# A change to a kernel

A Trainium2 kernel in raw Bass. Each change is traced through the code before it is run; then its result is given, and at the end why.

## The inputs

The reference program's inputs, by name, type and shape:

~~~text
L0_attn_hidden_state: float32 [8, 256, 128]
L0_attn_attention_mask: int32 [4, 256]
L0_attn_w_q: float32 [128, 128]
L0_attn_w_k: float32 [128, 128]
L0_attn_w_v: float32 [128, 128]
L0_attn_w_o: float32 [128, 128]
L0_ffn_ln1_g: float32 [128]
L0_ffn_ln1_b: float32 [128]
L0_ffn_attn_w: float32 [128, 128]
L0_ffn_ln2_g: float32 [128]
L0_ffn_ln2_b: float32 [128]
L0_ffn_gate_w: float32 [8, 128]
L0_ffn_gate_proj: float32 [8, 512, 128]
L0_ffn_up_proj: float32 [8, 512, 128]
L0_ffn_down_proj: float32 [8, 128, 512]
~~~

## The kernel

This version passes the check below. Parts that the changes do not touch are left out, as marked.

~~~python
from contextlib import ExitStack
import concourse.bass as bass
from concourse import mybir
P = 128
F32 = mybir.dt.float32
BF16 = mybir.dt.bfloat16
U32 = mybir.dt.uint32
I32 = mybir.dt.int32
ALU = mybir.AluOpType
ACT = mybir.ActivationFunctionType
AX = mybir.AxisListType
EPS = 1e-5
# ... lines 13 to 18 left out
EXPERTS = 8
# ... lines 20 to 22 left out
ROW = 132
C_IDENT, C_UPPER, C_ONES, C_IOTA, C_REGION, C_DEST = 0, 128, 256, 384, 400, 416
C_LOWER, C_STEP, C_TILE, C_PAD, C_SHARE, C_END = 424, 488, 504, 544, 676, 684
# ... lines 26 to 41 left out
def block_kernel(nc, x, wqk, wv, wo, attn_w, gate_w, norms, gate_up, down, consts, out):
    NB, S, D = x.shape
    QT = S // P
    NT = NB * QT
    TOKENS = NB * S
    INTER = down.shape[1] // EXPERTS
    IC = INTER // P
    REGION = TOKENS + P
    TILES = -(-(TOP * TOKENS + EXPERTS * (P - 1)) // P)
# ... lines 51 to 57 stand in the diff
    ys = nc.dram_tensor("routed_results", [TOP * TOKENS, D], F32, kind="Internal").ap()
    ctx = ExitStack()
    with ctx:
        def sb(name, shape, dt=F32):
            return ctx.enter_context(nc.sbuf_tensor(name, shape, dt))
        def bank(name):
            return ctx.enter_context(nc.psum_tensor(name, [P, 512], F32))
        def sem(name):
            return ctx.enter_context(nc.semaphore(name))
        cst = sb("cst", [P, C_END])
        ident = cst[:, C_IDENT:C_IDENT + P]
        iota8 = cst[:, C_IOTA:C_IOTA + 16].rearrange("p (t e) -> p t e", e=EXPERTS)
        region_base = cst[:, C_REGION:C_REGION + 16]
        ident_b = sb("ident_b", [P, P], BF16)
# ... lines 72 to 78 stand in the diff
        wqk_sb = sb("wqk_sb", [P, 2, P])
        wv_sb = sb("wv_sb", [P, P])
        wo_sb = sb("wo_sb", [P, P])
        attn_w_sb = sb("attn_w_sb", [P, P])
        gate_w_sb = sb("gate_w_sb", [P, EXPERTS])
        norms_sb = sb("norms_sb", [P, 4])
        x_sb = sb("x_sb", [P, NT, D])
        x2_sb = sb("x2_sb", [P, NT, D])
        h_sb = sb("h_sb", [P, NT, D])
# ... lines 88 to 92 left out
        xn = sb("xn", [P, QT, D])
        xnT = sb("xnT", [P, 2, S])
        parts = sb("parts", [P, 2, 2, PARTS, S], BF16)
        rest1 = sb("rest1", [P, 2, S])
        stacks = sb("stacks", [P, 2, 2, HEADS, S], BF16)
        q_stack, k_stack = stacks[:, 0], stacks[:, 1]
        neg_max = sb("neg_max", [P, 2, QT, HEADS])
        shift = sb("shift", [P, 2, QT, SHIFT_ROWS, HD], BF16)
        shiftT = sb("shiftT", [16, 2, S], BF16)
        v_aug = sb("v_aug", [P, 2, QT, HEADS, 32])
        probs = sb("probs", [P, 8, QT, S])
        u_sb = sb("u_sb", [P, 4, S])
# ... lines 105 to 111 stand in the diff
        y_r = sb("y_r", [P, QT])
        y_nb = sb("y_nb", [P, QT])
        yn = sb("yn", [P, QT, D])
        z_st = sb("z_st", [P, QT, 6])
        z_mv = sb("z_mv", [P, QT, 2])
        z_ve = sb("z_ve", [P, 2, QT])
        z_r = sb("z_r", [P, 2, QT])
        z_nb = sb("z_nb", [P, QT])
        z = sb("z", [P, QT, D])
        zn = sb("zn", [P, QT, D])
        znT = sb("znT", [P, S])
        h_st = sb("h_st", [P, QT, 6])
        h_mv = sb("h_mv", [P, QT, 2])
# ... lines 125 to 127 left out
        rows = sb("rows", [P, 2, QT, TOP, ROW])
        tT = sb("tT", [P, S])
# ... lines 130 to 135 left out
        before = sb("before", [P, 2, EXPERTS], BF16)
        gap = sb("gap", [P, QT])
        gap_e = sb("gap_e", [P, QT])
# ... lines 139 to 143 left out
        cnt = sb("cnt", [P, EXPERTS])
# ... lines 145 to 156 left out
        pad_at = sb("pad_at", [P, EXPERTS], I32)
        rows_in = sb("rows_in", [P, RING, ROW])
# ... lines 159 to 164 left out
        res = sb("res", [P, RING, D])
        room = stacks[:, :, :, :, :].rearrange("p w a h s -> p (w a h s)").bitcast(F32)
        ya = room[:, 0:TOP * NT * D].rearrange("p (c t d) -> p c t d", c=TOP, d=D)
        o1 = on = room[:, TOP * NT * D:(TOP + 1) * NT * D].rearrange("p (t d) -> p t d", d=D)
        o2 = x3 = room[:, (TOP + 1) * NT * D:(TOP + 2) * NT * D].rearrange("p (t d) -> p t d", d=D)
# ... lines 170 to 176 left out
        ps_max, ps_exp, ps_pv, ps_a, ps_c, ps_d = ps[0:2], ps[2:4], ps[4], ps[5], ps[6], ps[7]
        ps_gate, ps_up, ps_rT, ps_res = ps[0:2], ps[2:4], ps[4:6], ps[6:8]
        s_cst, s_wqk, s_wvo, s_wffn = sem("consts_in"), sem("wqk_in"), sem("small_weights_in"), sem("ffn_weights_in")
        s_xin = [sem("x_in_0"), sem("x_in_1"), sem("x_in_rest")]
        s_const_b, s_stack_ones, s_vzero, s_rows0 = sem("bf16_consts"), sem("stack_ones"), sem("v_ones"), sem("rows_cleared")
        s_xst, s_xmv, s_xve, s_xr = sem("x_stats"), sem("x_mean_var"), sem("x_var_eps"), sem("x_rstd")
        s_half = sem("exponents_ready")
        s_xnb, s_xnow, s_ynb, s_znb, s_hnb = sem("x_bias"), sem("x_scales_at_hand"), sem("y_bias"), sem("z_bias"), sem("h_bias")
        s_xn, s_xnT_ps, s_xnT = sem("x_normed"), sem("xT_in_psum"), sem("xT_in_sbuf")
        s_qk_ps, s_hi, s_rest, s_mid, s_lo = sem("qk_in_psum"), sem("high_part"), sem("rest_after_high"), sem("middle_part"), sem("low_part")
        s_parts = [sem("parts_in_dram_0"), sem("parts_in_dram_1")]
        s_stack = [[sem(f"stack_in_{p}{f}") for f in range(2)] for p in range(2)]
        s_v_ps, s_v = sem("v_in_psum"), sem("v_in_sbuf")
        s_smax_ps, s_smax = sem("max_scores_in_psum"), sem("max_found")
        s_sh_hi, s_sh, s_shT_ps, s_shT = sem("shift_high"), sem("shift_low"), sem("shiftT_in_psum"), sem("shiftT_in_sbuf")
        s_shin = [sem("shift_rows_in_0"), sem("shift_rows_in_1")]
# ... lines 193 to 199 stand in the diff
        s_hst, s_hmv, s_hve, s_hr, s_hn = sem("h_stats"), sem("h_mean_var"), sem("h_var_eps"), sem("h_rstd"), sem("h_normed")
        s_tT_ps, s_tT, s_lg_ps, s_lg = sem("tT_in_psum"), sem("tT_in_sbuf"), sem("logits_in_psum"), sem("logits_in_sbuf")
        s_top, s_idx, s_oh, s_chb, s_inb, s_bef = sem("top_values"), sem("top_indices"), sem("one_hots"), sem("chosen_bf16"), sem("batch_counted"), sem("counts_before")
        s_gap, s_gape, s_gaps, s_w0, s_w1 = sem("logit_gap"), sem("gap_exp"), sem("gap_sum"), sem("weight_0"), sem("weight_1")
        s_pl_ps, s_pl, s_slot = sem("places_in_psum"), sem("chosen_places_in_sbuf"), sem("slots_ready")
# ... lines 205 to 211 stand in the diff
        s_res_ps, s_aux, s_res = sem("result_in_psum"), sem("weight_and_destination"), sem("result_ready")
        s_ysc = [sem(f"results_scattered_{i}") for i in range(RING)]
        s_ya = [sem("results_in_0"), sem("results_in_1")]
        s_o1, s_o2, s_ost, s_omv, s_ove, s_or, s_on, s_x3 = (sem("h_plus_first"), sem("ffn_out"), sem("ffn_stats"), sem("ffn_mean_var"),
                                                            sem("ffn_var_eps"), sem("ffn_rstd"), sem("ffn_normed"), sem("x3_ready"))
        s_onb, s_out = sem("ffn_bias"), sem("out_written")
        block = ctx.enter_context(nc.Block())
# ... lines 219 to 223 left out
        def tile_at(b, t):
            return at(b.n * QT + t)
        def scattered(b):
            return SCATTER * (b.pair + 1) + 16 * b.parity
        def wait(eng, s, value, own=False):
            if not isinstance(value, int) or value > 0:
                eng.wait_ge(s, value)
                if own and not isinstance(value, int):
                    eng.nop(nofuse=True)
        def pipeline(eng, step):
# ... lines 234 to 236 left out
            with eng.Fori(0, (NB - 4) // 2) as i:
                step(Batch(i * 2 + 2, 0, i + 1), a=True, m=True, e=True, c=True, d=True)
                step(Batch(i * 2 + 3, 1, i + 1), a=True, m=True, e=True, c=True, d=True)
            step(fixed(NB - 2), a=False, m=True, e=True, c=True, d=True)
            step(fixed(NB - 1), a=False, m=False, e=True, c=True, d=True)
            step(fixed(NB), a=False, m=False, e=False, c=True, d=True)
            step(fixed(NB + 1), a=False, m=False, e=False, c=False, d=True)
        def max_turn(s, m, e, h):
# ... lines 245 to 250 stand in the diff
            with eng.Fori(1, TILES // RING - 1) as i:
                for slot in range(RING):
                    body(Tile(i * RING + slot, slot, i))
            for n in range(TILES - RING, TILES):
                body(fixed_tile(n), last=n == TILES - 1)
        def units(eng, body):
            with eng.Fori(0, NB // 4) as i:
                for slot in range(2):
                    body(Tile(i * 2 + slot, slot, i))
        def at(n, k=1):
            return slice(n, n + k) if isinstance(n, int) else bass.ds(n, k)
        @block.sync
        def _(sp):
            sp.dma_start(x_sb[:, 0:QT, :], x[0].rearrange("(t p) d -> p t d", p=P)).then_inc(s_xin[0], 16)
            sp.dma_start(cst[:, :], consts).then_inc(s_cst, 16)
            sp.dma_start(wqk_sb[:, :, :], wqk).then_inc(s_wqk, 16)
            sp.dma_start(x_sb[:, QT:2 * QT, :], x[1].rearrange("(t p) d -> p t d", p=P)).then_inc(s_xin[1], 16)
            sp.dma_start(wv_sb[:, :], wv).then_inc(s_wvo, 16)
            sp.dma_start(wo_sb[:, :], wo).then_inc(s_wvo, 16)
            sp.dma_start(attn_w_sb[:, :], attn_w).then_inc(s_wvo, 16)
            sp.dma_start(gate_w_sb[:, :], gate_w).then_inc(s_wvo, 16)
            sp.dma_start(norms_sb[:, :], norms).then_inc(s_wvo, 16)
            sp.dma_start(x_sb[:, 2 * QT:NT, :], x[2:NB].rearrange("b (t p) d -> p (b t) d", p=P)).then_inc(s_xin[2], 16)
            def send_parts(b):
                wait(sp, s_lo, b.n + 1, own=True)
                for f in range(2):
                    sp.dma_start(parts_dram[b.parity, f].rearrange("w i c t -> c (w i) t"),
                                 parts[64 * f:64 * f + 64, b.parity].rearrange("c w i t -> c (w i) t")).then_inc(s_parts[f], 16)
            def stack(b, f, between=lambda: None):
                wait(sp, s_parts[f], 16 * (b.n + 1), own=True)
                wait(sp, s_sexp_ps, (b.n - 2) * HEADS + HD * f + HD, own=True)
                k_parts = parts_dram[b.parity, f, 1].rearrange("i (d s) t -> (i d) (s t)", s=HD)
                sp.dma_start(k_stack[0:STACK, b.parity, HD * f:HD * f + HD, :],
                             k_parts.unsqueeze(0).to_broadcast([PARTS, PARTS * HD, HD * S])).then_inc(s_stack[b.parity][f], 16)
                for i in range(PARTS):
# ... lines 286 to 288 left out
                    sp.dma_start(q_stack[24 * i:24 * i + 24, b.parity, HD * f:HD * f + HD, :],
                                 q_part.unsqueeze(0).to_broadcast([PARTS, HD, HD * S])).then_inc(s_stack[b.parity][f], 16)
            def shift_rows(b, f):
                wait(sp, s_shT, 2 * b.n + f + 1, own=True)
                sp.dma_start(q_stack[STACK:STACK + SHIFT_ROWS, b.parity, HD * f:HD * f + HD, :], shiftT[:, f, :]
                             ).then_inc(s_shin[f], 16)
            def step(s, a, m, e, c, d, first=False):
# ... lines 296 to 302 left out
                if e:
                    shift_rows(s, 1)
                    for w_sb, w in ((gate_up_sb, gate_up), (down_sb, down)):
                        share = w.shape[1] // NB
                        cols = slice(s.n * share, s.n * share + share) if isinstance(s.n, int) else bass.ds(s.n * share, share)
                        sp.dma_start(w_sb[:, cols], w[:, cols]).then_inc(s_wffn, 16)
                if a:
                    send_parts(s.plus(2))
                    stack(s.plus(2), 0, between=lambda: shift_rows(s.plus(1), 0))
                elif m:
                    shift_rows(s.plus(1), 0)
                if a:
# ... lines 315 to 327 stand in the diff
                wait(sp, s_aux, t.n - RING + 1, own=True)
                sp.dma_start(rows_in[:, t.slot, :], xs[bass.ds(row, P), :]).then_inc(s_rin[t.slot], 16)
            tiles(sp, load_rows)
            for s_ in s_ysc:
                sp.wait_ge(s_, TILES // RING * 16)
            ys_v = ys.rearrange("(c t p) d -> p c t d", c=TOP, p=P)
            out_v = out.rearrange("b (t p) d -> p (b t) d", p=P)
            def load(n):
                for c in range(TOP):
                    sp.dma_start(ya[:, c, n * UT:n * UT + UT, :], ys_v[:, c, n * UT:n * UT + UT, :]).then_inc(s_ya[n % 2], 16)
            def store(u):
                for k in range(2):
                    wait(sp, s_x3, 2 * u.n + k + 1, own=True)
                    tiles_ = at(u.n * UT + k * QT, QT)
                    sp.dma_start(out_v[:, tiles_, :], x3[:, tiles_, :]).then_inc(s_out, 16)
            for n in range(NB // 2):
                if n >= 2:
                    sp.wait_ge(s_onb, n - 1)
                load(n)
            units(sp, store)
            sp.wait_ge(s_out, 16 * NB)
        @block.tensor
        def _(pe):
# ... lines 351 to 363 left out
            def project_qk(b):
                wait(pe, s_xnT, b.n + 1)
                for w in range(2):
                    last = nc.tensor.matmul(ps_a[:, w * S:w * S + S], wqk_sb[:, w, :], xnT[:, b.parity, :], start=True, stop=True)
# ... lines 368 to 373 left out
            def max_scores(b, h):
# ... lines 375 to 377 left out
                for t in range(QT):
                    last = nc.tensor.matmul(ps_max[h % 2][:, t * S:t * S + S], q_stack[0:STACK, b.parity, h, t * P:t * P + P],
                                            k_stack[0:STACK, b.parity, h, :], start=True, stop=True)
                last.then_inc(s_smax_ps, 1)
            def exp_scores(b, h):
# ... lines 383 to 385 left out
                for t in range(QT):
                    last = nc.tensor.matmul(ps_exp[h % 2][:, t * S:t * S + S], k_stack[:, b.parity, h, t * P:t * P + P],
                                            q_stack[:, b.parity, h, :], start=True, stop=True)
                last.then_inc(s_sexp_ps, 1)
            def pv(b, g):
# ... lines 391 to 395 left out
                for t in range(QT):
                    for j in range(4):
                        h = 4 * g + j
                        last = nc.tensor.matmul(ps_pv[32 * j:32 * j + 32, (g % 2) * S:(g % 2) * S + S],
# ... lines 400 to 402 left out
            def ctx_tile(b, t):
                for g in range(4):
                    last = nc.tensor.transpose(ps_c[:, g * P:g * P + P], u_sb[:, g, t * P:t * P + P], ident)
                last.then_inc(s_uT, 1)
            def ctx_T(b):
                wait(pe, s_ctx, 2 * b.n + 2)
                for t in range(QT):
                    last = nc.tensor.transpose(ps_c[:, t * P:t * P + P], ctx_sb[:, t, :], ident)
                last.then_inc(s_ctxT_ps, 1)
# ... lines 412 to 435 left out
            def step(s, a, m, e, c, d, first=False):
                A, M, C, D_ = s.plus(2), s.plus(1), s.plus(-1), s.plus(-2)
# ... lines 438 to 442 left out
                    project_qk(A)
                for h in range(HEADS):
                    turn = max_turn(s, m, e, h)
                    if turn:
                        max_scores(*turn)
                    if e:
                        exp_scores(s, h)
# ... lines 450 to 456 stand in the diff
                        x_T(A, lambda: wait(pe, s_shT, 2 * s.n + 1))
                    if h == 3 and e:
                        shift_T(s, 1, (lambda: wait(pe, s_xnT, A.n + 1)) if a else (lambda: wait(pe, s_shT, 2 * s.n + 1)))
                    if h == 2 and d:
                        if not m:
                            wait(pe, s_pl, D_.n)
                        zn_T(D_)
                    if h == 4 and c:
                        wait(pe, s_ctx, 2 * C.n + 1)
                        ctx_tile(C, 1)
                    if h == 4 and d:
                        two_tiles(D_, ps_d, s_znT, D_.n + 1, znT, attn_w_sb[:, :], P, s_aw_ps)
# ... lines 469 to 473 left out
                    if h == 6 and c:
                        ctx_T(C)
                    if h == 8 and c:
                        two_tiles(C, ps_c, s_ctxT, C.n + 1, ctxT, wo_sb[:, :], P, s_y_ps)
# ... lines 478 to 481 left out
                    if h == 9 and d:
                        h_T(D_)
                    if h == 11 and m:
                        shift_T(M, 0, lambda: wait(pe, s_v, M.n + 1))
                    if h == 11 and d:
                        two_tiles(D_, ps_d, s_tT, D_.n + 1, tT, gate_w_sb[:, :], EXPERTS, s_lg_ps)
                    if h == 13 and e:
                        pv(s, 2)
                    if h == 15 and d:
                        wait(pe, s_lg, D_.n + 1)
                        places(D_)
# ... lines 493 to 499 left out
            nc.tensor.matmul(ps_c[:, 0:EXPERTS], ones_b[:, :], before[:, NB % 2, :], start=True, stop=True).then_inc(s_cnt_ps, 1)
            pe.wait_ge(s_tab, TABLE_STEPS)
# ... lines 502 to 518 left out
            def down_product(t):
                p = t.parity
                col = pe.value_load(table[0:1, 2, at(t.n)], min_val=0, max_val=(EXPERTS - 1) * INTER)
                wait(pe, s_hid, t.n + 1)
                wait(pe, s_res, t.n - 1)
                for k in range(IC):
                    last = nc.tensor.matmul(ps_res[p][:, 0:P], hidT[:, p, k * P:k * P + P],
                                            down_sb[:, bass.ds(col + k * P, P)], start=(k == 0), stop=(k == IC - 1))
# ... lines 527 to 539 left out
        def _(act):
            def x_T(b):
                wait(act, s_xnT_ps, b.n + 1)
                nc.scalar.copy(xnT[:, b.parity, :], ps_a[:, 0:S]).then_inc(s_xnT, 1)
            def high_part(b):
                wait(act, s_qk_ps, b.n + 1)
                nc.scalar.copy(parts[:, b.parity, :, 0, :], ps_a[:, :].rearrange("p (w t) -> p w t", w=2)).then_inc(s_hi, 1)
            def middle_part(b):
                wait(act, s_rest, b.n + 1)
                nc.scalar.copy(parts[:, b.parity, :, 1, :], rest1[:, :, :]).then_inc(s_mid, 1)
            def normed(src, dst, r, nb, done):
                for t in range(QT):
                    nc.scalar.activation(dst(t), src(t), ACT.Identity, bias=nb(t), scale=r(t)).then_inc(done, 1)
            def x_normed(b):
                wait(act, s_xnow, b.n + 1)
                wait(act, s_xnT_ps, b.n)
                now = x_now[:, b.parity]
                normed(lambda t: x_sb[:, tile_at(b, t), :], lambda t: xn[:, t, :],
# ... lines 558 to 565 stand in the diff
                       lambda t: z_r[:, 0, t:t + 1], lambda t: z_nb[:, t:t + 1], s_z)
            def h_normed(b):
                wait(act, s_hnb, b.n + 1)
                normed(lambda t: h_sb[:, tile_at(b, t), :], lambda t: rows[:, b.parity, t, 0, 0:P],
                       lambda t: h_r[:, t:t + 1], lambda t: h_nb[:, t:t + 1], s_hn)
            def v_out(b):
                wait(act, s_v_ps, b.n + 1)
                nc.scalar.copy(v_aug[:, b.parity, :, :, 0:HD],
                               ps_a[:, 0:QT * P].rearrange("p (t h d) -> p t h d", t=QT, d=HD)).then_inc(s_v, 1)
            def exps(b, h):
# ... lines 576 to 578 left out
                act.wait_ge(s_sexp_ps, b.n * HEADS + h + 1)
                nc.scalar.activation(probs[:, h % 8, :, :].rearrange("p t s -> p (t s)"), ps_exp[h % 2][:, :], ACT.Exp,
                                     scale=SCALE).then_inc(s_exp, 1)
            def pv_out(b, k):
                wait(act, s_pv, b.n * 4 + 2 * k + 2)
                if k == 0:
                    wait(act, s_uT, 2 * b.n)
                nc.scalar.copy(u_sb[:, 2 * k:2 * k + 2, :].rearrange("p g s -> p (g s)"), ps_pv[:, :]).then_inc(s_u, 1)
# ... lines 587 to 595 stand in the diff
                                     scale=norms_sb[:, k:k + 1]).then_inc(done, 1)
            def gap_exp(b):
                wait(act, s_gap, b.n + 1)
                nc.scalar.activation(gap_e[:, :], gap[:, :], ACT.Exp).then_inc(s_gape, 1)
            def step(s, a, m, e, c, d, first=False):
                A, M, C, D_ = s.plus(2), s.plus(1), s.plus(-1), s.plus(-2)
                if first:
                    x_normed(M)
# ... lines 604 to 612 left out
                for h in range(HEADS):
# ... lines 614 to 617 left out
                    if h == 1 and c:
                        pv_out(C, 1)
                    if h == 2 and a and e:
                        x_T(A)
                    if h == 2 and d:
                        affine(D_, s_znT_ps, znT[:, :], s_znT, 0)
                    if h == 3 and d:
                        z_of(D_)
                    if h == 5 and a and e:
                        high_part(A)
                    if h == 6 and c:
                        ctx_T(C)
                    if h == 7 and a and e:
# ... lines 631 to 638 stand in the diff
                        affine(D_, s_tT_ps, tT[:, :], s_tT, 2)
                    if h == 10 and e:
                        pv_out(s, 0)
                    if h == 11 and c:
                        y_normed(C)
# ... lines 644 to 651 stand in the diff
                nc.scalar.activation(rT[:, t.parity, :], ps_rT[t.parity][:, 0:P], ACT.Identity, bias=norms_sb[:, 3:4],
                                     scale=norms_sb[:, 2:3]).then_inc(s_rT, 1)
            def silu_of(t, first=False, last=False):
                if first:
                    row_T(t)
                if not last:
                    row_T(t.plus(1))
                wait(act, s_gate, t.n + 1)
                wait(act, s_hid, t.n - 1)
                nc.scalar.activation(silu[:, t.parity, :], ps_gate[t.parity][:, :], ACT.Silu).then_inc(s_silu, 1)
            tiles(act, silu_of)
            def normed_o(u):
                wait(act, s_onb, u.n + 1)
                for t in range(UT):
                    nc.scalar.activation(on[:, at(u.n * UT + t), :], o2[:, at(u.n * UT + t), :], ACT.Identity,
                                         bias=o_nb[:, u.slot, t:t + 1], scale=o_r[:, u.slot, t:t + 1]).then_inc(s_on, 1)
# ... lines 668 to 676 stand in the diff
            def x_stats(first, last):
                for t in range(first, last):
                    nc.vector.bn_stats(x_st[:, t, :], x_sb[:, t, :]).then_inc(s_xst, 1)
                dve.wait_ge(s_xst, last)
                for t in range(first, last):
                    nc.vector.bn_aggr(x_mv[:, t, :], x_st[:, t, :]).then_inc(s_xmv, 1)
            def x_scales(b):
                dve.wait_ge(s_xnb, min(b.n + 1, 3) if isinstance(b.n, int) else 3)
                nc.vector.tensor_copy(x_now[:, b.parity], x_rn[:, :, tiles_of(b)]).then_inc(s_xnow, 1)
            def zn_of(b):
                wait(dve, s_zr, b.n + 1)
                for t in range(QT):
                    nc.vector.tensor_scalar(zn[:, t, :], x2_sb[:, tile_at(b, t), :], z_mv[:, t, 0:1], z_r[:, 1, t:t + 1],
# ... lines 690 to 713 left out
            def ctx_tile(b, t):
                wait(dve, s_uT, 2 * b.n + t + 1)
                u = ps_c[:, :].rearrange("p (h r) -> p h r", r=32)
                nc.vector.reciprocal(den_r[:, t, :], u[:, :, HD:HD + 1].rearrange("p h r -> p (h r)")).then_inc(s_den, 1)
                wait(dve, s_den, 2 * b.n + t + 1)
                nc.vector.tensor_tensor(ctx_sb[:, t, :].rearrange("p (h d) -> p h d", d=HD), u[:, :, 0:HD],
                                        den_r[:, t, :].unsqueeze(2).to_broadcast([P, HEADS, HD]), ALU.mult).then_inc(s_ctx, 1)
            def h_out(b):
# ... lines 722 to 728 stand in the diff
            def top_two(b):
                wait(dve, s_lg, b.n + 1, own=True)
                for t in range(QT):
                    nc.vector.max(top8[:, t, :], logits[:, t, :]).then_inc(s_top, 1)
                wait(dve, s_top, 2 * b.n + 2, own=True)
                for t in range(QT):
                    nc.vector.max_index(idx8[:, t, :], top8[:, t, :], logits[:, t, :]).then_inc(s_idx, 1)
# ... lines 736 to 741 left out
            def both_choices(b):
                wait(dve, s_oh, b.n + 1)
                nc.vector.tensor_tensor(chosen_b[:, b.parity], chosen[:, 0], chosen[:, 1], ALU.add).then_inc(s_chb, 1)
            def slots_and_counts(b):
# ... lines 746 to 749 left out
                nc.vector.tensor_tensor(in_batch[:, :], chosen_b[:, b.parity, 0, :], chosen_b[:, b.parity, 1, :], ALU.add).then_inc(s_inb, 1)
                wait(dve, s_pl, b.n + 1)
                with nc.allow_low_precision(reason="the sum is a whole number below 2 ** 24"):
                    nc.vector.tensor_reduce(slot[:, b.parity, :], place_c[:, :, :].rearrange("p c (t e) -> p (c t) e", e=EXPERTS),
                                            AX.X, ALU.add).then_inc(s_slot, 1)
                wait(dve, s_inb, b.n + 1)
                nc.vector.tensor_tensor(before[:, 1 - b.parity, :], before[:, b.parity, :], in_batch[:, :], ALU.add).then_inc(s_bef, 1)
            def step(s, a, m, e, c, d, first=False):
                A, M, C, D_ = s.plus(2), s.plus(1), s.plus(-1), s.plus(-2)
# ... lines 759 to 763 left out
                for h in range(HEADS):
# ... lines 765 to 773 left out
                    if h == 0 and d:
                        zn_of(D_)
                    if h == 3 and e:
                        shift_out(s, 1)
                    if h == 2 and c:
                        ctx_tile(C, 0)
                    if h == 4 and c:
                        ctx_tile(C, 1)
# ... lines 782 to 796 stand in the diff
                        logits_out(D_)
                    if h == 11 and m:
                        shift_out(M, 0)
                    if h == 12 and d:
                        top_two(D_)
                    if h == 12 and d:
                        one_hots(D_)
                    if h == 13 and d:
# ... lines 805 to 811 stand in the diff
            nc.vector.tensor_copy(ident_b[:, :], ident).then_inc(s_const_b, 1)
            nc.vector.tensor_copy(upper_b[:, :], cst[:, C_UPPER:C_UPPER + P]).then_inc(s_const_b, 1)
            nc.vector.tensor_copy(ones_b[:, :], cst[:, C_ONES:C_ONES + P]).then_inc(s_const_b, 1)
            nc.vector.tensor_copy(before[:, 0, :], cst[:, C_SHARE:C_END]).then_inc(s_bef, 1)
            dve.wait_ge(s_bef, 1)
            for b in range(2):
                dve.wait_ge(s_xin[b], 16)
# ... lines 819 to 822 left out
                nc.vector.memset(stacks[:, 1, p].rearrange("p h s -> p (h s)").bitcast(F32), TWO_ONES).then_inc(s_stack_ones, 1)
            pipeline(dve, step)
            steps = [0]
            def link(instruction):
                steps[0] += 1
                instruction.then_inc(s_tab, 1)
                dve.wait_ge(s_tab, steps[0])
            def row_of(column, n):
# ... lines 831 to 836 stand in the diff
            link(nc.vector.tensor_reduce(n_tiles[:, :], tile_gt[:, :, :], AX.X, ALU.add))
            link(nc.vector.tensor_tensor(tile_lo[:, :, :], n_tiles[:, :].unsqueeze(1).to_broadcast([P, EXPERTS, EXPERTS]), tri, ALU.mult))
            link(nc.vector.tensor_reduce(tile_end[:, :], tile_lo[:, :, :], AX.X, ALU.add))
            link(nc.vector.tensor_tensor(past[:, :, :], row_of(C_TILE, TILES).unsqueeze(2).to_broadcast([P, TILES, EXPERTS]),
                                         tile_end[:, :].unsqueeze(1).to_broadcast([P, TILES, EXPERTS]), ALU.is_ge))
            link(nc.vector.tensor_tensor(past_n[:, :, :], past[:, :, :], n_tiles[:, :].unsqueeze(1).to_broadcast([P, TILES, EXPERTS]),
                                         ALU.mult))
            link(nc.vector.tensor_reduce(tile_e[:, :], past[:, :, :], AX.X, ALU.add))
            link(nc.vector.tensor_reduce(tile_s[:, :], past_n[:, :, :], AX.X, ALU.add))
            link(nc.vector.tensor_tensor(tile_row[:, 0, :], row_of(C_TILE, TILES), tile_s[:, :], ALU.subtract))
            link(nc.vector.tensor_scalar(tile_w[:, 1, :], tile_e[:, :], EXPERTS - 0.5, float(P), ALU.is_lt, ALU.mult))
            link(nc.vector.tensor_tensor(tile_row[:, 1, :], tile_row[:, 0, :], tile_w[:, 1, :], ALU.mult))
# ... lines 849 to 855 stand in the diff
                p = t.slot
                wait(dve, s_rin[p], t.round * 16 + 16)
                wait(dve, s_ysc[p], t.round * 16)
                nc.vector.tensor_copy(dest[:, p:p + 1], rows_in[:, p, P + 1:P + 2])
                nc.vector.tensor_copy(weight[:, p:p + 1], rows_in[:, p, P:P + 1]).then_inc(s_aux, 1)
            def hidden(t):
                p = t.parity
# ... lines 863 to 871 left out
            def place_weights(t):
                col = dve.value_load(table[0:1, 1, at(t.n)], min_val=0, max_val=(EXPERTS - 1) * 2 * INTER)
                wait(dve, s_up, t.n - 1)
                nc.vector.tensor_copy(w_now[:, t.parity, :], gate_up_sb[:, bass.ds(col, 2 * INTER)]).then_inc(s_wn, 1)
# ... lines 876 to 887 left out
            def add(u):
                n, p = u.n, u.slot
                dve.wait_ge(s_ya[p], u.round * 32 + 32)
                nc.vector.tensor_tensor(o1[:, unit(u), :], ya[:, 0, unit(u), :], h_sb[:, unit(u), :], ALU.add).then_inc(s_o1, 1)
                wait(dve, s_o1, n + 1)
                nc.vector.tensor_tensor(o2[:, unit(u), :], ya[:, 1, unit(u), :], o1[:, unit(u), :], ALU.add).then_inc(s_o2, 1)
                wait(dve, s_o2, n + 1, own=True)
                for t in range(UT):
                    nc.vector.bn_stats(o_st[:, p, t, :], o2[:, at(n * UT + t), :]).then_inc(s_ost, 1)
                wait(dve, s_ost, n * UT + UT, own=True)
                for t in range(UT):
                    nc.vector.bn_aggr(o_mv[:, p, t, :], o_st[:, p, t, :]).then_inc(s_omv, 1)
            units(dve, add)
        @block.gpsimd
        def _(pool):
            def rstd(b, mv, ve, nm, r, nb, s_mv, s_ve, s_r, s_nb):
                wait(pool, s_mv, 2 * b.n + 2, own=True)
                nc.gpsimd.tensor_scalar(ve[:, :], mv[:, :, 1], EPS, None, ALU.add).then_inc(s_ve, 1)
                nc.gpsimd.tensor_scalar(nm[:, :], mv[:, :, 0], -1.0, None, ALU.mult).then_inc(s_ve, 1)
                wait(pool, s_ve, 2 * b.n + 2, own=True)
                nc.gpsimd.tensor_tensor(r[:, :], ve[:, :], neg_half[:, 0:QT], ALU.pow).then_inc(s_r, 1)
                wait(pool, s_r, b.n + 1, own=True)
                nc.gpsimd.tensor_tensor(nb[:, :], nm[:, :], r[:, :], ALU.mult).then_inc(s_nb, 1)
            def low_part(b):
                wait(pool, s_mid, b.n + 1, own=True)
                nc.gpsimd.tensor_tensor(parts[:, b.parity, :, 2, :], rest1[:, :, :], parts[:, b.parity, :, 1, :],
                                        ALU.subtract).then_inc(s_lo, 1)
            def x_rstd(first, last, count):
                pool.wait_ge(s_xmv, last)
                nc.gpsimd.tensor_scalar(x_ve[:, first:last], x_mv[:, first:last, 1], EPS, None, ALU.add).then_inc(s_xve, 1)
                nc.gpsimd.tensor_scalar(neg_mean[:, first:last], x_mv[:, first:last, 0], -1.0, None, ALU.mult).then_inc(s_xve, 1)
                pool.wait_ge(s_xve, 2 * count)
                nc.gpsimd.tensor_tensor(x_rn[:, 0, first:last], x_ve[:, first:last], neg_half[:, 0:last - first], ALU.pow).then_inc(s_xr, 1)
# ... lines 921 to 923 left out
            def x2(b):
                wait(pool, s_yn, 2 * b.n + 2, own=True)
                nc.gpsimd.tensor_tensor(x2_sb[:, tiles_of(b), :], yn[:, :, :], x_sb[:, tiles_of(b), :], ALU.add).then_inc(s_x2, 1)
            def z_rstd(b):
                wait(pool, s_zmv, 2 * b.n + 2, own=True)
                nc.gpsimd.tensor_scalar(z_ve[:, 0, :], z_mv[:, :, 1], EPS, None, ALU.add).then_inc(s_zve, 1)
                nc.gpsimd.tensor_scalar(z_ve[:, 1, :], z_mv[:, :, 1], 1.0 + EPS, EPS * EPS, ALU.mult, ALU.add).then_inc(s_zve, 1)
                nc.gpsimd.tensor_scalar(neg_mean_z[:, :], z_mv[:, :, 0], -1.0, None, ALU.mult).then_inc(s_zve, 1)
                wait(pool, s_zve, 3 * b.n + 3, own=True)
                nc.gpsimd.tensor_tensor(z_r[:, :, :].rearrange("p a t -> p (a t)"), z_ve[:, :, :].rearrange("p a t -> p (a t)"),
                                        neg_half[:, 0:2 * QT], ALU.pow).then_inc(s_zr, 1)
                wait(pool, s_zr, b.n + 1, own=True)
                nc.gpsimd.tensor_tensor(z_nb[:, :], neg_mean_z[:, :], z_r[:, 0, :], ALU.mult).then_inc(s_znb, 1)
            def copy_rows(b):
                wait(pool, s_hn, 2 * b.n + 2, own=True)
                nc.gpsimd.tensor_scalar(rows[:, b.parity, :, 1, 0:P], rows[:, b.parity, :, 0, 0:P], 1.0, 0.0, ALU.mult, ALU.add).then_inc(s_hn2, 1)
                at = rows[:, b.parity, :, :, P + 1]
                nc.gpsimd.tensor_scalar(at, at, float(2 * S), None, ALU.add).then_inc(s_dst, 1)
            def weights(b):
                wait(pool, s_gape, b.n + 1, own=True)
                nc.gpsimd.tensor_scalar(gap_s[:, :], gap_e[:, :], 1.0, None, ALU.add).then_inc(s_gaps, 1)
                wait(pool, s_gaps, b.n + 1, own=True)
                nc.gpsimd.tensor_tensor(rows[:, b.parity, :, 0, P], gap_s[:, :], neg_one[:, :], ALU.pow).then_inc(s_w0, 1)
                wait(pool, s_w0, b.n + 1, own=True)
                nc.gpsimd.tensor_tensor(rows[:, b.parity, :, 1, P], gap_e[:, :], rows[:, b.parity, :, 0, P], ALU.mult).then_inc(s_w1, 1)
            def scatter(b):
                wait(pool, s_hn2, b.n + 1, own=True)
                wait(pool, s_dst, b.n + 1, own=True)
                wait(pool, s_w1, b.n + 1, own=True)
                wait(pool, s_slot, b.n + 1, own=True)
                for k in range(TOP):
                    for t in range(QT):
                        j = k * QT + t
                        nc.gpsimd.indirect_dma_start(
                            out=xs[:, :], out_offset=bass.IndirectOffsetOnAxis(ap=slot[:, b.parity, j:j + 1], axis=0),
                            in_=rows[:, b.parity, t, k, :], in_offset=None,
                            bounds_check=EXPERTS * REGION - 1, oob_is_err=False).then_inc(s_scat[b.parity], 16)
            def step(s, a, m, e, c, d, first=False):
                C, D_ = s.plus(-1), s.plus(-2)
                if first:
# ... lines 964 to 972 left out
                    nc.gpsimd.tensor_copy(rows[:, :, :, :, P + 1], cst[:, C_DEST:C_DEST + 8].rearrange("p (a t c) -> p a t c", a=2, t=QT)
                                          ).then_inc(s_rows0, 1)
                    pool.wait_ge(s_rows0, 2)
                    nc.gpsimd.dma_start(xs[EXPERTS * REGION:EXPERTS * REGION + P, :], cst[:, C_PAD:C_PAD + ROW]).then_inc(s_scat[1], 16)
                    x_rstd(2 * QT, NT, 3)
                if d:
                    prev = D_.plus(-2 if isinstance(D_.n, int) else -1)
                    if not isinstance(prev.n, int) or prev.n >= 0:
                        wait(pool, s_scat[prev.parity], scattered(prev), own=True)
                    rstd(D_, h_mv, h_ve, neg_mean_h, h_r, h_nb, s_hmv, s_hve, s_hr, s_hnb)
                if a and e:
                    low_part(s.plus(2))
                if d:
                    copy_rows(D_)
                if c:
                    rstd(C, y_mv, y_ve, neg_mean_y, y_r, y_nb, s_ymv, s_yve, s_yr, s_ynb)
                    x2(C)
                    z_rstd(C)
                if d:
                    weights(D_)
                    scatter(D_)
            nc.gpsimd.memset(neg_half[:, :], -0.5).then_inc(s_half, 1)
# ... lines 995 to 999 left out
            pool.wait_ge(s_tab, TABLE_STEPS)
            def scatter_results(t):
                p = t.slot
                wait(pool, s_res, t.n + 1, own=True)
                nc.gpsimd.indirect_dma_start(
                    out=ys[:, :], out_offset=bass.IndirectOffsetOnAxis(ap=dest[:, p:p + 1], axis=0),
# ... lines 1006 to 1013 left out
            def finish(u):
                n, p = u.n, u.slot
                wait(pool, s_omv, n * UT + UT, own=True)
                nc.gpsimd.tensor_scalar(o_ve[:, p, :], o_mv[:, p, :, 1], EPS, None, ALU.add).then_inc(s_ove, 1)
                nc.gpsimd.tensor_scalar(neg_mean_o[:, p, :], o_mv[:, p, :, 0], -1.0, None, ALU.mult).then_inc(s_ove, 1)
                wait(pool, s_ove, 2 * n + 2, own=True)
                nc.gpsimd.tensor_tensor(o_r[:, p, :], o_ve[:, p, :], neg_half[:, 0:UT], ALU.pow).then_inc(s_or, 1)
                wait(pool, s_or, n + 1, own=True)
                nc.gpsimd.tensor_tensor(o_nb[:, p, :], neg_mean_o[:, p, :], o_r[:, p, :], ALU.mult).then_inc(s_onb, 1)
                for k in range(2):
                    tiles_ = at(n * UT + k * QT, QT)
                    wait(pool, s_on, n * UT + k * QT + QT, own=True)
                    nc.gpsimd.tensor_tensor(x3[:, tiles_, :], on[:, tiles_, :], x2_sb[:, tiles_, :], ALU.add).then_inc(s_x3, 1)
            units(pool, finish)
def constants(np, tokens, batch, region):
# ... lines 1029 to 1040 left out
    c[:, C_TILE:C_TILE + C_PAD - C_TILE] = np.arange(C_PAD - C_TILE)
    c[:, C_SHARE:C_END] = np.arange(EXPERTS) * (region // P)
    c[:, C_PAD + P + 1] = TOP * tokens
# ... lines 1044 to 1076 left out
~~~

## The check

Each version is built for the chip and then run in the instruction-level simulator with its race detector on. The run must end, and the outputs must be finite and agree with the reference within bounds. A version can fail by a data race, a semaphore race, a deadlock, NaN or inf, wrong values, a read of memory that it has not written, or a refusal by the build. The simulator fills memory that was never written with NaN and refuses most reads of bytes that still belong to an earlier tile. The race detector takes semaphore waits and drains, with what follows from them, as order. Queue order serves between TensorE's matmuls and transposes, except in the row-tile case below; on another engine it does not order a compute instruction's write after an earlier compute instruction's read, whatever the distance. It also counts as data races, when nothing orders them, two engines on one PSUM bank and 32-partition quadrant, reads included; two matmuls from different row tiles of one tiling mode into one bank and quadrant; and two Pool instructions in which different Q7 cores both read or both write the same 16 partitions, the cores being counted from each operand's start partition. A wait on an engine's compute instruction covers its earlier compute instructions. Most reads of SBUF or PSUM bytes last written under another tensor's name are refused, padding included.

## Change 1, to the kernel above

~~~diff
--- before.py
+++ after.py
@@ -51,7 +51,7 @@
     TILES += -TILES % RING
     SCALE = 1.0 / float(D) ** 0.5
     SCATTER = TOP * QT * 16
-    TABLE_STEPS = 16
+    TABLE_STEPS = 15
     assert D == P and QT == 2 and HEADS * HD == D and (EXPERTS - 1) * (REGION // P) + NT <= 256
     xs = nc.dram_tensor("routed_rows", [EXPERTS * REGION + P, ROW], F32, kind="Internal").ap()
     parts_dram = nc.dram_tensor("qk_parts", [2, 2, 2, PARTS, P // 2, S], BF16, kind="Internal").ap()
@@ -72,7 +72,7 @@
         upper_b = sb("upper_b", [P, P], BF16)
         ones_b = sb("ones_b", [P, P], BF16)
         neg_half = sb("neg_half", [P, NT])
-        table_loaded = sb("table_loaded", [P, 1])
+        table_loaded = sb("table_loaded", [P, 2])
         neg_one = sb("neg_one", [P, QT])
         neg_mean = sb("neg_mean", [P, NT])
         neg_mean_y, neg_mean_z, neg_mean_h = sb("neg_mean_y", [P, QT]), sb("neg_mean_z", [P, QT]), sb("neg_mean_h", [P, QT])
@@ -105,7 +105,6 @@
         den_r = sb("den_r", [P, QT, HEADS])
         ctx_sb = sb("ctx_sb", [P, QT, D])
         ctxT = sb("ctxT", [P, S])
-        y_sb = sb("y_sb", [P, QT, D])
         y_st = sb("y_st", [P, QT, 6])
         y_mv = sb("y_mv", [P, QT, 2])
         y_ve = sb("y_ve", [P, QT])
@@ -193,7 +192,7 @@
         s_sexp_ps, s_exp, s_pv = sem("exp_scores_in_psum"), sem("probs_ready"), sem("pv_group_done")
         s_u = sem("pv_bank_copied")
         s_uT, s_den, s_ctx = sem("ctx_tile_in_psum"), sem("denominators_inverted"), sem("ctx_tile_ready")
-        s_ctxT_ps, s_ctxT, s_y_ps, s_y = sem("ctxT_in_psum"), sem("ctxT_in_sbuf"), sem("y_in_psum"), sem("y_in_sbuf")
+        s_ctxT_ps, s_ctxT, s_y_ps = sem("ctxT_in_psum"), sem("ctxT_in_sbuf"), sem("y_in_psum")
         s_yst, s_ymv, s_yve, s_yr, s_yn, s_x2 = sem("y_stats"), sem("y_mean_var"), sem("y_var_eps"), sem("y_rstd"), sem("y_normed"), sem("x2_ready")
         s_zst, s_zmv, s_zve, s_zr, s_z, s_zn = sem("x2_stats"), sem("x2_mean_var"), sem("x2_var_eps"), sem("x2_rstd"), sem("z_ready"), sem("z_normed")
         s_znT_ps, s_znT, s_aw_ps, s_h = sem("znT_in_psum"), sem("znT_in_sbuf"), sem("attn_w_in_psum"), sem("h_ready")
@@ -205,7 +204,7 @@
         s_hn2, s_dst = sem("rows_copied"), sem("destinations_written")
         s_scat = [sem("rows_scattered_0"), sem("rows_scattered_1")]
         s_cnt_ps, s_tab = sem("counts_in_psum"), sem("table_step")
-        s_pad = sem("padding_written")
+        s_pad_at, s_pad = sem("ends_of_filled_rows"), sem("padding_written")
         s_rin = [sem(f"rows_in_{i}") for i in range(RING)]
         s_wn, s_rT_ps, s_rT = sem("expert_weights_placed"), sem("rowsT_in_psum"), sem("rowsT_in_sbuf")
         s_gate, s_up, s_silu, s_hid = sem("gate_in_psum"), sem("up_in_psum"), sem("silu_ready"), sem("hidden_ready")
@@ -245,6 +244,11 @@
             if h < LAG:
                 return (s, HEADS - LAG + h) if e else None
             return (s.plus(1), h - LAG) if m else None
+        def write_padding(eng, experts):
+            eng.wait_ge(s_pad_at, 1)
+            for e in experts:
+                row = eng.value_load(pad_at[0:1, e:e + 1], min_val=0, max_val=EXPERTS * REGION - P)
+                eng.dma_start(xs[bass.ds(row, P), :], cst[:, C_PAD:C_PAD + ROW]).then_inc(s_pad, 16)
         def tiles(eng, body):
             for n in range(RING):
                 body(fixed_tile(n), first=n == 0)
@@ -315,13 +319,11 @@
                     stack(s.plus(2), 1)
             sp.wait_ge(s_stack_ones, 3)
             pipeline(sp, step)
-            sp.wait_ge(s_tab, TABLE_STEPS)
-            for e_ in range(EXPERTS):
-                row = sp.value_load(pad_at[0:1, e_:e_ + 1], min_val=0, max_val=EXPERTS * REGION - P)
-                sp.dma_start(xs[bass.ds(row, P), :], cst[:, C_PAD:C_PAD + ROW]).then_inc(s_pad, 16)
+            write_padding(sp, range(0, EXPERTS, 2))
             sp.wait_ge(s_pad, 16 * EXPERTS)
             for p in range(2):
                 sp.wait_ge(s_scat[p], scattered(fixed(NB - 2 + p)))
+            sp.wait_ge(s_tab, TABLE_STEPS)
             def load_rows(t, first=False, last=False):
                 row = sp.value_load(table[0:1, 0, at(t.n)], min_val=0, max_val=EXPERTS * REGION)
                 wait(sp, s_rT_ps, t.n - RING + 1, own=True)
@@ -450,7 +452,7 @@
                     if h == 0 and c:
                         pv(C, 3)
                     if h == 2 and c:
-                        wait(pe, s_y, C.n)
+                        wait(pe, s_yn, 2 * C.n)
                         wait(pe, s_u, 2 * C.n + 2)
                         ctx_tile(C, 0)
                     if h == 2 and a and e:
@@ -558,8 +560,7 @@
                        lambda t: now[:, 0, t:t + 1], lambda t: now[:, 1, t:t + 1], s_xn)
             def y_normed(b):
                 wait(act, s_ynb, b.n + 1)
-                wait(act, s_y, b.n + 1)
-                normed(lambda t: y_sb[:, t, :], lambda t: yn[:, t, :], lambda t: y_r[:, t:t + 1], lambda t: y_nb[:, t:t + 1], s_yn)
+                normed(lambda t: ps_c[:, t * P:t * P + P], lambda t: yn[:, t, :], lambda t: y_r[:, t:t + 1], lambda t: y_nb[:, t:t + 1], s_yn)
             def z_of(b):
                 wait(act, s_znb, b.n + 1)
                 normed(lambda t: x2_sb[:, tile_at(b, t), :], lambda t: z[:, t, :],
@@ -587,9 +588,6 @@
             def ctx_T(b):
                 wait(act, s_ctxT_ps, b.n + 1)
                 nc.scalar.copy(ctxT[:, :], ps_c[:, 0:S]).then_inc(s_ctxT, 1)
-            def y_out(b):
-                wait(act, s_y_ps, b.n + 1)
-                nc.scalar.copy(y_sb[:, :, :].rearrange("p t d -> p (t d)"), ps_c[:, 0:S]).then_inc(s_y, 1)
             def affine(b, ready, dst, done, k):
                 wait(act, ready, b.n + 1)
                 nc.scalar.activation(dst, ps_d[:, 0:S], ACT.Identity, bias=norms_sb[:, k + 1:k + 2],
@@ -631,8 +629,6 @@
                         middle_part(A)
                     if h == 7 and d:
                         h_normed(D_)
-                    if h == 8 and c:
-                        y_out(C)
                     if h == 9 and m:
                         v_out(M)
                     if h == 9 and d:
@@ -644,8 +640,10 @@
                     if h == 14 and d:
                         gap_exp(D_)
             act.wait_ge(s_half, 1)
-            nc.scalar.activation(table_loaded[:, :], neg_half[:, 0:1], ACT.Exp)
+            nc.scalar.activation(table_loaded[:, 0:1], neg_half[:, 0:1], ACT.Exp)
             pipeline(act, step)
+            write_padding(act, range(1, EXPERTS, 2))
+            nc.scalar.activation(table_loaded[:, 1:2], neg_half[:, 0:1], ACT.Silu)
             def row_T(t):
                 wait(act, s_rT_ps, t.n + 1)
                 wait(act, s_up, t.n - 1)
@@ -668,9 +666,10 @@
             units(act, normed_o)
         @block.vector
         def _(dve):
-            def stats(b, src, st, mv, s_st, s_mv):
+            def stats(src, st, s_st):
                 for t in range(QT):
                     nc.vector.bn_stats(st[:, t, :], src(t)).then_inc(s_st, 1)
+            def mean_var(b, st, mv, s_st, s_mv):
                 wait(dve, s_st, 2 * b.n + 2, own=True)
                 for t in range(QT):
                     nc.vector.bn_aggr(mv[:, t, :], st[:, t, :]).then_inc(s_mv, 1)
@@ -722,7 +721,6 @@
                 wait(dve, s_aw_ps, b.n + 1)
                 nc.vector.tensor_tensor(h_sb[:, tiles_of(b), :], ps_d[:, 0:S].rearrange("p (t d) -> p t d", t=QT), z[:, :, :],
                                         ALU.add).then_inc(s_h, 1)
-                wait(dve, s_h, b.n + 1, own=True)
             def logits_out(b):
                 wait(dve, s_lg_ps, b.n + 1)
                 nc.vector.tensor_copy(logits[:, :, :].rearrange("p t e -> p (t e)"), ps_d[:, 0:QT * EXPERTS]).then_inc(s_lg, 1)
@@ -782,15 +780,20 @@
                     if h == 4 and d:
                         wait(dve, s_z, 2 * D_.n + 2)
                         h_out(D_)
+                    if h == 4 and d:
+                        wait(dve, s_h, D_.n + 1, own=True)
+                        stats(lambda t: h_sb[:, tile_at(D_, t), :], h_st, s_hst)
                     if h == 5 and d:
-                        stats(D_, lambda t: h_sb[:, tile_at(D_, t), :], h_st, h_mv, s_hst, s_hmv)
+                        mean_var(D_, h_st, h_mv, s_hst, s_hmv)
                     if h == 6 and a and e:
                         rest_of(A)
                     if h == 9 and m:
                         shift_high(M, 0)
+                    if h == 8 and c:
+                        wait(dve, s_y_ps, C.n + 1, own=True)
+                        stats(lambda t: ps_c[:, t * P:t * P + P], y_st, s_yst)
                     if h == 9 and c:
-                        wait(dve, s_y, C.n + 1, own=True)
-                        stats(C, lambda t: y_sb[:, t, :], y_st, y_mv, s_yst, s_ymv)
+                        mean_var(C, y_st, y_mv, s_yst, s_ymv)
                     if h == 10 and m:
                         shift_low(M, 0)
                     if h == 11 and d:
@@ -805,7 +808,9 @@
                         both_choices(D_)
                     if h == 13 and c:
                         wait(dve, s_x2, C.n + 1, own=True)
-                        stats(C, lambda t: x2_sb[:, tile_at(C, t), :], z_st, z_mv, s_zst, s_zmv)
+                        stats(lambda t: x2_sb[:, tile_at(C, t), :], z_st, s_zst)
+                    if h == 14 and c:
+                        mean_var(C, z_st, z_mv, s_zst, s_zmv)
                     if h == 15 and d:
                         slots_and_counts(D_)
             dve.wait_ge(s_cst, 16)
@@ -831,6 +836,7 @@
                 return cst[:, column:column + n]
             tri = row_of(C_LOWER, EXPERTS * EXPERTS).rearrange("p (a b) -> p a b", b=EXPERTS)
             dve.wait_ge(s_cnt_ps, 1)
+            nc.vector.tensor_copy(pad_at[:, :], ps_c[:, 0:EXPERTS]).then_inc(s_pad_at, 1)
             link(nc.vector.tensor_tensor(cnt[:, :], ps_c[:, 0:EXPERTS], region_base[:, 0:EXPERTS], ALU.subtract))
             link(nc.vector.tensor_tensor(tile_gt[:, :, :], cnt[:, :].unsqueeze(2).to_broadcast([P, EXPERTS, 16]),
                                          row_of(C_STEP, 16).unsqueeze(1).to_broadcast([P, EXPERTS, 16]), ALU.is_gt))
@@ -849,7 +855,6 @@
             link(nc.vector.scalar_tensor_tensor(table[:, 0, :], tile_e[:, :], float(REGION), tile_row[:, 1, :], ALU.mult, ALU.add))
             link(nc.vector.tensor_scalar(table[:, 1, :], tile_e[:, :], float(EXPERTS - 1), float(2 * INTER), ALU.min, ALU.mult))
             link(nc.vector.tensor_scalar(table[:, 2, :], tile_e[:, :], float(EXPERTS - 1), float(INTER), ALU.min, ALU.mult))
-            link(nc.vector.tensor_tensor(pad_at[:, :], cnt[:, :], region_base[:, 0:EXPERTS], ALU.add))
             assert steps[0] == TABLE_STEPS
             dve.wait_ge(s_wffn, 32 * NB)
             def aux(t):
~~~

### Trace

1. Hunks in order.
 - `TABLE_STEPS` 16 → 15.
 - `table_loaded` [P,1] → [P,2]; `y_sb` deleted (1024 bytes per partition freed).
 - `s_y` deleted, `s_pad_at` added.
 - New helper `write_padding`. SP runs it for even experts, ACT for odd ones; SP's `s_tab` wait moves below the pad and scatter waits.
 - PE's `ctx_tile(C, 0)` waits `s_yn >= 2*C.n`.
 - `y_normed` reads `ps_c`; `y_out` and its call are gone.
 - ACT gains a Silu activation into `table_loaded[:, 1:2]`.
 - DVE `stats` is split into `stats` and `mean_var`; the h, y and z halves land at h = 4/5, 8/9 and 13/14, and h_out's own wait moves to its caller.
 - `pad_at` is copied straight from `ps_c`; its old link is removed.

2. Link count. The printed links are cnt, tile_gt, n_tiles, tile_lo, tile_end, past, past_n, tile_e, tile_s, tile_row 0, tile_w 1, tile_row 1, and table 0, 1, 2. That is 15. With the old `pad_at` link it was 16, so no link hides in an omitted line. `assert steps[0] == TABLE_STEPS` holds, and the waits of PE, Pool and SP for 15 are reached.

3. `pad_at` value. Old: `cnt = ps_c - region_base`, then `pad_at = cnt + region_base`, which is `ps_c`. New: `tensor_copy(pad_at[:, :], ps_c[:, 0:EXPERTS])`, fp32 PSUM into an I32 SBUF tile. The values are whole numbers, so the conversion is exact. VectorE may read PSUM, and the output is SBUF. The copy follows `dve.wait_ge(s_cnt_ps, 1)`. Expert 7's largest end is 7·REGION + TOKENS = 8·REGION − P, exactly `max_val`.

4. Is `ps_c` overwritten too early? `ps_res[0]` is `ps[6]`, which is `ps_c`. PE passes `pe.wait_ge(s_tab, TABLE_STEPS)` before the tile phase; that covers DVE's earlier copy. The copy and the `cnt` instruction are two reads by one engine, so no conflict arises.

5. Padding semaphores. SP issues experts 0, 2, 4, 6 and ACT 1, 3, 5, 7, each after `s_pad_at >= 1`. All eight add 16 to `s_pad`, from two queues. Can a mixture satisfy the wait early? The only wait is `s_pad >= 16 * EXPERTS` = 128, the full total, so no subset meets it. The Trainium skill's DMA page says partial counts identify no bytes; here none is waited for. ACT may issue a plain DMA as HWDGE, per the same page.

6. Padding versus other accesses to `xs`. Do the pads collide with scatters still in flight? A pad covers [end, end + P) of its expert, and the slots lie below the end; REGION = TOKENS + P keeps each pad in its own region. In the old order also, pads were issued before the `s_scat` waits and `s_tab` does not follow from the last scatter's completion. What separates them is addresses, which are unchanged. `load_rows` reads come after `s_pad`, both `s_scat` waits and `s_tab`, all on SP. The table read therefore remains ordered after `s_tab` = 15.

7. ACT after the pipeline. `write_padding(act, …)` waits for DVE, which waits for PE's count matmul. That matmul reads `before[:, NB % 2, :]`, the running sum DVE closes in `slots_and_counts` at the last step's h = 15, past ACT's final pipeline work. ACT has left its pipeline, so no cycle forms. The Silu reads `neg_half[:, 0:1]`, written by Pool and covered by `s_half`; it writes column 1 while the Exp wrote column 0, so the two writes are disjoint.

8. `ps_c` through one batch. PE: ctx_tile 0 (h=2), ctx_tile 1 (h=4, after `s_ctx`), ctx_T (h=6, after `s_ctx = 2b+2`), y (h=8, after `s_ctxT`). New readers: DVE bn_stats after `s_y_ps >= b+1`, then ACT's two activations after `s_ynb >= b+1`.
 Does `s_ynb` replace both ACT's `s_y` wait and the bank separation? The chain is bn_stats → `s_yst` 2b+2 → bn_aggr → `s_ymv` 2b+2 → Pool → `s_ynb`. So ACT reads after both DVE reads ended, and after PE's y matmuls. No two engines share the bank.

9. Reuse of the bank. For C.n = 0 the wait is 0 and is skipped. For C.n = 1 it is 2, both tiles of batch 0. In the middle, C.n = 5 waits for 10, batches 0–4; for the last, C.n = NB−1, 2NB−2. `s_yn` is raised only by ACT, once per tile, so the value names exact instructions. After the last batch, x2, then z, then the whole d step of batch NB−1 follow `s_yn`; the final `before` value comes out of that step. Lines 493 to 499, ahead of the count matmul, are not printed. The body of `places` is in omitted lines too; the printed `wait(pe, s_pl, D_.n)` ahead of `zn_T` associates it with `ps_d`'s reuse rather than the ctx bank.

10. Deadlock at the earlier DVE wait? DVE at h=8 waits for PE's y of h=8. That needs `s_ctxT` from ACT at h=6, which needs ctx_T, which needs `s_ctx` from DVE at h=2 and 4. ACT's h=5 to 7 work needs PE, DVE's h=6 `rest_of` and DVE's h=5 `mean_var` through Pool. Everything printed lies earlier in DVE's queue. Removing ACT's h=8 wait only loosens ACT. At h=9 DVE emits `mean_var`, Pool answers, ACT normalizes at h=11, and DVE asks for `s_x2` at h=13: consistent.

11. Orders formerly supplied by `s_y`. DVE's wait on ACT's `y_out` also covered earlier ACT reads. The new `s_y_ps` still covers ACT through ctx_T (h=6), because PE waited on `s_ctxT`. Lost directly are only h=7's `middle_part` and `h_normed`. `middle_part` reads `rest1`; the next DVE overwrite should come after the next `s_hi`, issued by ACT after it (the body of `rest_of` is omitted). `h_normed` reads `h_sb` rows of its own batch, which are not rewritten. Gap reads at h=14 of the preceding step precede ACT's ctx_T. When c is false, `s_y` supplied nothing before either.

12. Statistics buffers. `y_st`: the batch b write must follow bn_aggr of b−1. DVE waited on `s_x2` for b−1 at h=13, which follows `s_ymv` of b−1 through Pool and ACT. `y_mv` read by Pool closes the same way. `z_st`: `zn_of` waits on `s_zr`, after `s_zmv`. `h_st`: the previous step's `s_lg_ps` follows `s_hn` and hence `s_hmv`. `h_sb` before bn_stats: `wait(dve, s_h, D_.n + 1, own=True)` stands immediately before `stats`. Each `mean_var` waits for 2b+2 bn_stats.

13. Pool and ACT overwrites. `yn` for b is written after `s_ynb` of b, issued by Pool after x2 of b−1, so the old read is finished. `y_r` and `y_nb` are rewritten after Pool waited for `s_yn` 2b in x2. `z_r` is rewritten after `s_yn` of this step (ACT h=11), behind `z_of` at h=3. `ctxT` is rewritten after the next `s_ctxT_ps`, behind PE's y.

14. Legality and space. bn_stats takes one PSUM input; ACTIVATE reads PSUM with SBUF scale and bias. SBUF use falls and the semaphore count is unchanged.

15. Weighing. No fault appears in the printed lines. The riskiest new access is ACT's read of `ps_c` beside DVE's statistics and PE's next `ctx_tile`; `wait(act, s_ynb, b.n + 1)` and `wait(pe, s_yn, 2 * C.n)` close both sides. Residual doubt lies in omitted waits. The forecast is a pass.

Verdict before the run: it passes the check (chance of passing: 87 in 100).

### Result

The version passed the check.

## Why change 1 passed

A near version failed with a data race:

~~~text
RaceCondition: Single-core race (core 0)
READ(gap_e) without proper synchronization with prior op WRITE(gap_e) which is Activation instruction #273, but this READ is only synchronized with Activation instructions through #272.
Prior Instruction I-3267 : ACT Activation wait:S[logit_gap]>=8 out=[dt.float32@gap_e_set:[[2, 128], [1, 2]]] in=[dt.float32@gap_set:[[2, 128], [1, 2]], 0, 1, 0] func=ActivationFunctionType.Exp  update:S[gap_exp]++1
Current Instruction I-3325 : ACT Activation out=[dt.float32@table_loaded_set:[[1, 128], [1, 1]]] in=[dt.float32@gap_e_set:[[2, 128], [1, 1]], 0, 1, 0] func=ActivationFunctionType.Silu 
~~~

From that version to this one:

~~~diff
--- before.py
+++ after.py
@@ -73,5 +73,5 @@
         ones_b = sb("ones_b", [P, P], BF16)
         neg_half = sb("neg_half", [P, NT])
-        table_loaded = sb("table_loaded", [P, 1])
+        table_loaded = sb("table_loaded", [P, 2])
         neg_one = sb("neg_one", [P, QT])
         neg_mean = sb("neg_mean", [P, NT])
@@ -641,8 +641,8 @@
                         gap_exp(D_)
             act.wait_ge(s_half, 1)
-            nc.scalar.activation(table_loaded[:, :], neg_half[:, 0:1], ACT.Exp)
+            nc.scalar.activation(table_loaded[:, 0:1], neg_half[:, 0:1], ACT.Exp)
             pipeline(act, step)
             write_padding(act, range(1, EXPERTS, 2))
-            nc.scalar.activation(table_loaded[:, :], gap_e[:, 0:1], ACT.Silu)
+            nc.scalar.activation(table_loaded[:, 1:2], neg_half[:, 0:1], ACT.Silu)
             def row_T(t):
                 wait(act, s_rT_ps, t.n + 1)
~~~

The weakest spot is the new Silu activation after ACT's pipeline. It reads `neg_half[:, 0:1]`, which Pool's memset writes with `.then_inc(s_half, 1)`, and ACT has passed `act.wait_ge(s_half, 1)` before its first Exp. The read is therefore ordered by a semaphore.

The near version read `gap_e[:, 0:1]` there. The message names the writer: ACT's own Exp, Activation #273 (I-3267, `logit_gap` >= 8), from `gap_exp`. The Silu (I-3325) is ordered with Activations only through #272. The new wait in `write_padding`, `eng.wait_ge(s_pad_at, 1)`, is on DVE's copy; nothing between the last Exp and the Silu waits on `s_gape`. The rule comes from the message and the check: ACT's read of what ACT itself wrote needs a semaphore wait or a drain behind the write. The Trainium skill's VectorE page gives the same need, saying AWS's compiler treats a same-engine read-after-write as needing a semaphore.

The edit also gives the two warm-up activations separate columns of `table_loaded`. The message does not mention a clash of their writes, and that half alone is not run.

The y path through `ps_c` also holds, by `wait(act, s_ynb, b.n + 1)` and `wait(pe, s_yn, 2 * C.n)`.

On a chip. No chip run of this version is shown, and a pass in the simulator leaves that open.

The trace in hindsight. The forecast was right. Step 7 decided it: `neg_half` is "covered by `s_half`", and the columns are disjoint.

Step 7 also says the count chain closes "past ACT's final pipeline work". That is false as an order: the near message shows synchronization only through #272, while the last `gap_exp` is #273. `slots_and_counts` waits on `s_pl` and `s_inb` in its printed lines, not on `s_gape`. The Silu's chosen source makes this harmless.

Step 11's "only" is too strong. `exps` runs once for each head and its calls stand in left-out lines of ACT's loop, so Exps issued between `ctx_T` and the old `y_out` were covered by the old wait too. They read `ps_exp` and write `probs`, which no printed DVE line touches.

Recounted and correct: 15 links, 128 for `s_pad`, 1024 bytes, and 8·REGION − P.

Steps 9 and 11 leaned on left-out lines (`places`, lines 493 to 499, `rest_of`); the pass settles those doubts for the simulator only.

To carry over. When a warm-up activation is added after a pipeline, check which semaphore covers its input, even when the same engine wrote that input; a wait on another engine reaches this engine's own instructions only up to the last which that engine's chain had waited for.
